# A change to a kernel

A Trainium2 kernel in raw Bass. Each change is traced through the code before it is run; then its result is given, and at the end why.

## The inputs

From the reference program:

~~~python
kernel_name = 'mk_metaformer_d1_conv_nchw768_r4_6ead0f'
~~~

The reference program's inputs, by name, type and shape:

~~~text
x: float32 [8, 192, 16, 16]
L0_conv_Wq: float32 [192, 192]
L0_conv_Wk: float32 [192, 192]
L0_conv_Wv: float32 [192, 192]
L0_conv_Wo_w: float32 [192, 192]
L0_conv_Wo_b: float32 [192]
L0_conv_rel_pos_bias: float32 [12, 225]
L0_conv_rel_coords: int32 [64, 64]
L0_ffn_Ws: float32 [192, 9]
L0_ffn_bs: float32 [9]
L0_ffn_W1: float32 [9, 192, 768]
L0_ffn_b1: float32 [9, 768]
L0_ffn_W2: float32 [9, 768, 192]
L0_ffn_b2: float32 [9, 192]
~~~

## The kernel

This version passes the check below. Parts that the changes do not touch are left out, as marked.

~~~python
from contextlib import ExitStack
import concourse.bass as bass
from concourse import mybir
F32 = mybir.dt.float32
F16 = mybir.dt.float16
I32 = mybir.dt.int32
U32 = mybir.dt.uint32
ALU = mybir.AluOpType
ACT = mybir.ActivationFunctionType
AX = mybir.AxisListType.X
B, C, IMG = 8, 192, 16
WS, NH = 8, 12
HD = C // NH
L = WS * WS
T = 128
NT = B * IMG * IMG // T
TPI = IMG * IMG // T
CH = 96
NE, FF = 9, 768
NF = FF // 128
NR = (NT * T + NE * (T - 1)) // T
TBL = (2 * WS - 1) ** 2
TH = (TBL + 1) // 2
HA = 128 // HD
HC = NH - HA
RC = HC * HD
NP = NH // 2
VW = HD + 1
PASSES = ((0, 0), (0, 1), (1, 0))
SV = 16.0
SF = 64.0
S_SCALE = 1.0 / float(HD) ** 0.5
LC = C - 128
TAIL = 128 - LC
XW = 2 * C + TAIL
KB = LC + 2
ER = 32
HI, MIX, BIAS, LO = range(4)
X_HI, X_LO, X_MIX, X_BIAS = range(4)
PACKED = ((HI, X_HI, 128), (LO, X_HI, 128), (HI, X_LO, 128), (MIX, X_MIX, 128), (BIAS, X_BIAS, KB))
def packed_transposes(pe, bank, rows, ident16):
    for block, col in ((X_HI, 0), (X_LO, C), (X_BIAS, C + 128)):
        pe.transpose(bank[:, block, :], rows[:, col:col + 128], ident16[:, :])
    for half in range(2):
        mm = pe.transpose(bank[half * LC:(half + 1) * LC, X_MIX, :], rows[:, 128:C], ident16[:, :])
    return mm
def to_windows(ap):
    return ap.rearrange("p (w i j) -> p i w j", w=2, j=WS)
def to_raster(ap):
    return ap.rearrange("p (i w j) -> p w i j", w=2, j=WS)
def build(nc, x, Wq, Wk, Wv, Wo_w, Wo_b, rpb, rel, Ws, bs, W1, b1, W2, b2, out):
    xs = nc.dram_tensor("sorted_tokens", (NR * T, 2 * C), F16, kind="Internal").ap()
    ys = nc.dram_tensor("sorted_outputs", (NR * T, C), F32, kind="Internal").ap()
    b1_rows = nc.dram_tensor("b1_rows", (2, NE, FF), F16, kind="Internal").ap()
    bias_by_head = nc.dram_tensor("bias_by_head", (NH, L, L), F32, kind="Internal").ap()
    with ExitStack() as whole:
        def sbw(name, shape, dt):
            return whole.enter_context(nc.sbuf_tensor(name, shape, dt))
        def sem(name):
            return whole.enter_context(nc.semaphore(name))
# ... lines 61 to 63 left out
        w1s = sbw("w1s", [128, NE, 4, FF], F16)
        w1stage = sbw("w1stage", [128, 2, FF], F32)
        w2stage = sbw("w2stage", [128, NF, C], F32)
        b2s = sbw("b2s", [2 * ER, C], F16)
        pid = sbw("pid", [2 * ER, 1], F32)
        w2s = sbw("w2s", [128, NE, 2, NF, C], F16)
# ... lines 70 to 84 left out
def attention(nc, g):
    (ident, ident16, ones16, w1s, w2s,  x2, xhl, xhT, lg, tri, ltm, eio, kio, jio, xs) = (
        g[n] for n in ("ident", "ident16", "ones16", "w1s", "w2s", "x2", "xhl", "xhT",
                       "lg", "tri", "ltm", "eio", "kio", "jio", "xs"))
    b2s, pid, w1stage, w2stage = (g[n] for n in ("b2s", "pid", "w1stage", "w2stage"))
# ... lines 90 to 93 left out
    VB = 4
    XI = 2
    HOT_E, WATT_E = NE - 6, NE - 2
    SB = 3
    HP = 32
    LG = L // 4
    with ExitStack() as ctx:
        def sb(name, shape, dt):
            return ctx.enter_context(nc.sbuf_tensor(name, shape, dt))
        def pb(name, cols, dt=F32):
            return ctx.enter_context(nc.psum_tensor(name, [128, cols], dt))
        def sem(name):
            return ctx.enter_context(nc.semaphore(name))
# ... lines 107 to 132 left out
        HL = L // 2
# ... lines 134 to 170 left out
        tails_ready = sem("tails_ready")
        wt_mm = sem("wt_mm")
        wt_kept = sem("wt_kept")
        small_hi = sem("small_hi")
        small_lo = sem("small_lo")
        hot_ready = sem("hot_ready")
        bias_mm = sem("bias_mm")
        bias_kept = sem("bias_kept")
        bias_stored = sem("bias_stored")
        away_ready = sem("away_ready")
        bias_ready = sem("bias_ready")
        w1_scaled = sem("w1_scaled")
        w2_scaled = sem("w2_scaled")
        w1_hi = sem("w1_hi")
        w1_low0 = sem("w1_low0")
        w1_zeroed = sem("w1_zeroed")
        b1_parked = sem("b1_parked")
        b1_stored = sem("b1_stored")
        w1_lo = sem("w1_lo")
        w2_hi = sem("w2_hi")
        w2_lo = sem("w2_lo")
        xT_mm = sem("xT_mm")
        x_kept = sem("x_kept")
        stat1 = sem("stat1")
        mv1 = sem("mv1")
        rstd1a = sem("rstd1a")
        rstd1 = sem("rstd1")
# ... lines 198 to 228 left out
        xhT_mm = sem("xhT_mm")
        xhT_ready = sem("xhT_ready")
        lg_mm = sem("lg_mm")
        lg_kept = sem("lg_kept")
        PE_PROGRAM = (("x_to_tokens", 0), ("project_values", 1), ("weights_to_keys_1", 4),
                      ("output_projection", 5), ("xh_to_channels", 7), ("project", 1), ("scores_0", 2),
                      ("attend", 4), ("logits", 7), ("normed_to_channels", 0), ("scores_1", 1),
                      ("weights_to_keys_0", 3), ("attended_to_channels", 4))
        ACT_PROGRAM = (("keep_x", 0), ("keep_attendedT", 5), ("v_high", 1), ("weightsT_hi_1", 4), ("split", 0),
                       ("keep_queries", 1), ("keep_xhT", 7), ("exponentials", 3), ("xh_high", 6), ("split", 0),
                       ("keep_normedT", 0), ("weightsT_hi_0", 3))
        DVE_PROGRAM = (("statistics_1", 0), ("weightsT_lo_0", 4), ("v_low", 1), ("weightsT_lo_1", 4),
                       ("residual", 5), ("xh", 6), ("normed", 0), ("head_blocks", 1), ("add_bias_0", 2),
                       ("normalise", 4), ("keep_logits", 7), ("add_bias_1", 1), ("row_max", 2))
        POOL_PROGRAM = (("rstd_1", 0), ("softmax_shift", 3), ("split", 0), ("rstd_2", 5), ("xh_low", 6),
                        ("split", 0))
        STEPS = NT + 1 + max(lag for program in (PE_PROGRAM, ACT_PROGRAM, DVE_PROGRAM, POOL_PROGRAM)
                             for _, lag in program)
        FIRST_SCORES = 1
        QUARTERS = 4 * (NE - 1)
        FIRST_SPLIT = 2
        STEPS = max(STEPS, FIRST_SPLIT + QUARTERS // 2)
        BIAS_BANKS = (p_s[:, 0:512], p_s[:, 512:1024])
        SCORE_COLS = (slice(0, HA * L), slice(HA * L, NH * L))
        WINDOW_HEADS = [(w, h) for w in range(2) for h in range(2)]
        def values(w, h):
            return p_v[w * L:(w + 1) * L, 0:C].rearrange("p (n h d) -> p n h d", n=NP, h=2)[:, :, h, :]
        def stages(step, program, functions, split):
            by_name = {f.__name__: f for f in functions}
            quarter = 2 * (step - FIRST_SPLIT)
            for name, lag in program:
                if name == "split":
                    if 0 <= quarter < QUARTERS:
                        split(quarter // 4, (0, 2, 1, 3)[quarter % 4])
                        quarter += 1
                elif 0 <= step - lag < NT:
                    by_name[name](step - lag)
        def ahead(stage, t, other):
            names = [name for name, _ in PE_PROGRAM]
            lags = dict(PE_PROGRAM)
            n = t + lags[stage] - lags[other] + (names.index(other) < names.index(stage))
            return max(0, min(n, NT))
        block = ctx.enter_context(nc.Block())
        @block.sync
        def _(sp):
            def packed(stage, weights, loaded):
                sp.dma_start(stage[:, HI, :], weights[0:128]).then_inc(loaded, 16)
                for half in range(2):
                    sp.dma_start(stage[half * LC:(half + 1) * LC, MIX, :], weights[128:C]).then_inc(loaded, 16)
            def image(b):
                if b >= XI:
                    sp.wait_ge(xT_mm, TPI * (b - XI + 1))
                sp.dma_start(xin[:, b % XI, :, :],
                             x[b].rearrange("(k c) i j -> c k (i j)", k=2)).then_inc(x_loaded[b % XI], 16)
            def bias_to_queries():
                sp.wait_ge(bias_kept, 2)
                for j in range(4):
                    sp.dma_start(bias_by_head[:, j * LG:(j + 1) * LG, :].rearrange("h l m -> h (l m)"),
                                 bias_rows[HP * j:HP * j + NH, :, :].rearrange("h b c -> h (b c)")
                                 ).then_inc(bias_stored, 16)
                sp.wait_ge(bias_stored, 16 * 4)
                for w in range(2):
                    sp.dma_start(bias[w * L:(w + 1) * L, :].rearrange("l (h m) -> l h m", h=NH),
                                 bias_by_head.rearrange("h l m -> l h m")).then_inc(bias_ready, 16)
# ... lines 293 to 299 left out
            packed(wsr, Ws, small_loaded)
            sp.dma_start(wsr[0:LC, BIAS, :], Ws[128:C]).then_inc(small_loaded, 16)
            for place in (LC, LC + 1):
                sp.dma_start(wsr[place:place + 1, BIAS, :], bs.unsqueeze(0)).then_inc(small_loaded, 16)
            sp.dma_start(b1stage, b1).then_inc(small_loaded, 16)
            for half in range(2):
                sp.dma_start(b2stage[half * ER:half * ER + NE, :], b2).then_inc(small_loaded, 16)
            image(1)
            sp.wait_ge(consts0, 7)
            sp.dma_start(w1s[LC:128, :, BIAS, :], zeros[LC:128, :].unsqueeze(1).to_broadcast([128 - LC, NE, FF])
                         ).then_inc(w1_zeroed, 16)
            for e in range(NE):
                if e >= 1:
                    sp.wait_ge(w1_hi, 2 * e)
                    sp.wait_ge(w1_lo, 2 * e)
                packed(w1stage, W1[e], w1_loaded)
                if e >= 1:
                    sp.wait_ge(w2_hi, 2 * e)
                    sp.wait_ge(w2_lo, 2 * e)
                sp.dma_start(w2stage[:, :, :], W2[e].rearrange("(f p) c -> p f c", p=128)).then_inc(w2_loaded, 16)
                if e + 2 < B:
                    image(e + 2)
                if e == 0:
                    bias_to_queries()
                if e == 0:
                    sp.wait_ge(small_lo, 6)
                    sp.wait_ge(w1_zeroed, 16)
                    sp.dma_start(b1_rows.rearrange("a e f -> e a f"), b1hl).then_inc(b1_parked, 16)
                    sp.wait_ge(b1_parked, 16)
                    for half in range(2):
                        sp.dma_start(w1s[LC + half:LC + half + 1, :, BIAS, :], b1_rows[half:half + 1, :, :]
                                     ).then_inc(b1_stored, 16)
            sp.wait_ge(xs_zeroed, 16)
            sp.wait_ge(b1_stored, 16 * 2)
            sp.wait_ge(w1_loaded, 16 * 3 * NE)
            sp.wait_ge(w2_loaded, 16 * NE)
        @block.gpsimd
        def _(pool):
            pool.memset(ident[:, :], 0.0).then_inc(consts0, 1)
            pool.memset(ident16[:, :], 0.0).then_inc(consts0, 1)
            pool.memset(tri[:, :], 1.0).then_inc(consts0, 1)
            pool.memset(mask[:, :], 1.0).then_inc(consts0, 1)
            pool.memset(ltm[:, :, :], 1.0).then_inc(consts0, 1)
            pool.memset(zeros, 0.0).then_inc(consts0, 1)
            pool.memset(minus_half[:, :], -0.5).then_inc(consts0, 1)
            pool.wait_ge(consts0, 7)
            for m in (ident, ident16):
                pool.affine_select(out=m[:, :], in_=m[:, :], compare_op=ALU.not_equal, fill=1.0, base=0,
# ... lines 348 to 369 left out
            def softmax_shift(t):
                pool.wait_ge(s_max, t + 1)
                s = sc[:, t % SB, :].rearrange("p (h m) -> p h m", h=NH)
                pool.tensor_tensor(s, s, mx[:, t % 2, :].unsqueeze(2).to_broadcast([128, NH, L]),
                                   ALU.subtract).then_inc(s_sub, 1)
            def inverse_deviation(t, ln, eps, ready, shifted, done):
                r = rstd[:, ln, t % 2:t % 2 + 1]
                pool.wait_ge(ready, t + 1)
                pool.tensor_scalar(r, mv[:, ln, t % 2, 1:2], eps, None, ALU.add).then_inc(shifted, 1)
                pool.wait_ge(shifted, t + 1)
                pool.tensor_tensor(r, r, minus_half[:, :], ALU.pow).then_inc(done, 1)
            def rstd_1(t):
                if t >= 2:
                    pool.wait_ge(xn_ready, t - 1)
                inverse_deviation(t, 0, 1e-6, mv1, rstd1a, rstd1)
            def rstd_2(t):
                if t >= 2:
                    pool.wait_ge(xh_ready, t - 1)
                inverse_deviation(t, 1, 1e-5, mv2, rstd2a, rstd2)
            def xh_low(t):
                pool.wait_ge(xh_hi, t + 1)
                pool.tensor_tensor(xhl[:, t, C:2 * C], xhf[:, :], xhl[:, t, 0:C], ALU.subtract
                                   ).then_inc(xh_lo, 1)
            def split_low(e, k):
                if k < 2:
                    pool.wait_ge(w1_hi, 2 * e + k + 1)
                    c = slice(k * FF // 2, (k + 1) * FF // 2)
                    pool.tensor_tensor(w1s[:, e, LO, c], w1stage[:, HI, c], w1s[:, e, HI, c], ALU.subtract
                                       ).then_inc(w1_low0, 1)
                    pool.wait_ge(w1_low0, 2 * e + k + 1)
                    mix = w1s[LC:128, e, MIX, c]
                    pool.tensor_tensor(mix, w1stage[LC:128, MIX, c], mix, ALU.subtract).then_inc(w1_lo, 1)
                    pool.wait_ge(w1_lo, 2 * e + k + 1)
                else:
                    r = slice((k - 2) * NF // 2, (k - 1) * NF // 2)
                    pool.wait_ge(w2_hi, 2 * e + k - 1)
                    pool.tensor_tensor(w2s[:, e, 1, r, :], w2stage[:, r, :], w2s[:, e, 0, r, :], ALU.subtract
                                       ).then_inc(w2_lo, 1)
            for step in range(STEPS):
                if step == 4:
                    pool.dma_start(xs.rearrange("(j p) c -> p j c", p=T),
                                   zeros[:, 0:2 * C].unsqueeze(1).to_broadcast([128, NR, 2 * C])).then_inc(xs_zeroed, 16)
                stages(step, POOL_PROGRAM, (rstd_1, softmax_shift, rstd_2, xh_low), split_low)
        @block.scalar
        def _(act):
            for i in range(2):
                act.dma_start(idx[i], rel.rearrange("l m -> (l m)")[i * HL * L:(i + 1) * HL * L].unsqueeze(0)
                              .to_broadcast([128, HL * L])).then_inc(idx_loaded[i], 16)
            def keep_weights():
                for m, bank in enumerate((p_qk, p_v, p_t[0], p_t[1])):
                    act.wait_ge(wt_mm, m + 1)
                    act.activation(wT[:, :, m * C:(m + 1) * C] if m < 3 else woT[0:CH, :, :],
                                   bank[0:CH, 0:2 * C].rearrange("p (k o) -> p k o", k=2), ACT.Copy,
                                   scale=SV if m == 2 else 1.0).then_inc(wt_kept, 1)
            def keep_table():
                act.wait_ge(tab_mm, 1)
                act.activation(tab16[:, :, 0, 0:NH], p_s[0:TH, 0:2 * NH].rearrange("p (k h) -> p k h", k=2), ACT.Copy
                               ).then_inc(small_hi, 1)
            def small_weights():
                act.wait_ge(small_loaded, 16 * 10)
                act.activation(ws16[:, HI:BIAS + 1, :], wsr[:, :, :], ACT.Copy, scale=SF).then_inc(small_hi, 1)
                act.activation(b2s[:, :], b2stage[:, :], ACT.Copy, scale=SF).then_inc(small_hi, 1)
                act.activation(b1hl[:, 0, :], b1stage, ACT.Copy, scale=SF).then_inc(small_hi, 1)
            def away_from_row():
                act.wait_ge(consts, 1)
                for i in range(2):
                    act.wait_ge(idx_loaded[i], 16)
                    act.activation(away[:, i, :], idx[i], ACT.Identity, bias=minus_row[:, 0:1]
                                   ).then_inc(away_ready, 1)
            def keep_bias():
                act.wait_ge(bias_mm, 1)
                for b, bank in enumerate(BIAS_BANKS):
                    act.activation(bias_rows[:, b, :], bank, ACT.Copy).then_inc(bias_kept, 1)
            def keep_x(t):
                act.wait_ge(xT_mm, t + 1)
                act.activation(x2[:, t, :], p_x[:, 0:C], ACT.Copy).then_inc(x_kept, 1)
            def keep_normedT(t):
                act.wait_ge(xnT_mm, t + 1)
                if t >= 2:
                    act.wait_ge(qk_mm, t - 1)
                    act.wait_ge(v_mm, t - 1)
                act.activation(xnT[:, t % 2, :, :], p_n[0:CH, 0:2 * T].rearrange("p (k n) -> p k n", k=2),
                               ACT.Copy).then_inc(xnT_ready, 1)
            def keep_queries(t):
                act.wait_ge(qk_mm, t + 1)
                if t >= 2:
                    act.wait_ge(s_mm[0], t - 1)
                    act.wait_ge(s_mm[1], t - 1)
                act.activation(q[:, t % 2, :, :], p_qk[:, 0:2 * T].rearrange("p (c n) -> p c n", c=2), ACT.Copy
                               ).then_inc(q_kept, 1)
                if t == 0:
                    keep_bias()
            def v_high(t):
                act.wait_ge(v_mm, t + 1)
                if t >= VB:
                    act.wait_ge(pv_mm, t - VB + 1)
                for w, h in WINDOW_HEADS:
                    act.activation(v2[h * L:(h + 1) * L, t % VB, 0, w, :, h, 0:HD], values(w, h), ACT.Copy
                                   ).then_inc(v_hi, 1)
            def exponentials(t):
                act.wait_ge(s_sub, t + 1)
                act.activation(sc[:, t % SB, :], sc[:, t % SB, :], ACT.Exp).then_inc(p_ready, 1)
            def weightsT_hi(t, h):
                act.wait_ge(pT_mm[h], t + 1)
                if t >= 2:
                    act.wait_ge(pv_mm, t - 1)
                act.activation(pT[:, t % 2, 0, 3 * h:3 * h + 3, :],
                               p_t[h][:, 0:3 * T].rearrange("p (n q) -> p n q", n=3), ACT.Copy).then_inc(pT_hi[h], 1)
            def weightsT_hi_0(t):
                weightsT_hi(t, 0)
            def weightsT_hi_1(t):
                weightsT_hi(t, 1)
            def keep_attendedT(t):
                act.wait_ge(oT_mm, t + 1)
                if t >= 1:
                    act.wait_ge(wo_mm, t)
                act.activation(oT[0:CH, :, :], p_n[0:CH, 0:2 * T].rearrange("p (k n) -> p k n", k=2),
                               ACT.Copy).then_inc(oT_ready, 1)
            def xh_high(t):
                act.wait_ge(xh_ready, t + 1)
                act.activation(xhl[:, t, 0:C], xhf[:, :], ACT.Copy).then_inc(xh_hi, 1)
            def keep_xhT(t):
                act.wait_ge(xhT_mm, t + 1)
                if t == B1_TILE:
                    act.wait_ge(b1_stored, 16 * 2)
                if t == NT - 2:
                    act.wait_ge(xs_zeroed, 16)
                    act.wait_ge(w1_zeroed, 16)
                act.activation(xhT[:, t, :, :], p_n[:, 0:2 * T].bitcast(F16).rearrange("p (b n) -> p b n", b=4),
                               ACT.Copy).then_inc(xhT_ready, 1)
            def split_high(e, k):
                if k < 2:
                    if k == 0:
                        act.wait_ge(w1_loaded, 16 * 3 * (e + 1))
                    c = slice(k * FF // 2, (k + 1) * FF // 2)
                    act.activation(w1stage[:, :, c], w1stage[:, :, c], ACT.Copy, scale=SF).then_inc(w1_scaled, 1)
                    act.wait_ge(w1_scaled, 2 * e + k + 1)
                    act.activation(w1s[0:LC, e, BIAS, c], w1stage[0:LC, MIX, c], ACT.Copy)
                    act.activation(w1s[:, e, HI:MIX + 1, c], w1stage[:, :, c], ACT.Copy).then_inc(w1_hi, 1)
                else:
                    if k == 2:
                        act.wait_ge(w2_loaded, 16 * (e + 1))
                        if e >= HOT_E:
                            act.wait_ge(bias_mm, 1)
                            act.wait_ge(wt_mm, 4)
                    r = slice((k - 2) * NF // 2, (k - 1) * NF // 2)
                    act.activation(w2stage[:, r, :], w2stage[:, r, :], ACT.Copy, scale=SF).then_inc(w2_scaled, 1)
                    act.wait_ge(w2_scaled, 2 * e + k - 1)
                    act.activation(w2s[:, e, 0, r, :], w2stage[:, r, :], ACT.Copy).then_inc(w2_hi, 1)
            away_from_row()
            for step in range(STEPS):
                if step == 1:
                    keep_weights()
                    keep_table()
                if step == 3:
                    small_weights()
                stages(step, ACT_PROGRAM, (keep_x, keep_normedT, keep_queries, v_high, exponentials, weightsT_hi_0,
                                           weightsT_hi_1, keep_attendedT, xh_high, keep_xhT), split_high)
        @block.vector
        def _(dve):
            dve.memset(tab[:, :], 0.0).then_inc(dve_consts, 1)
            dve.memset(wsr[LC:128, BIAS, :], 0.0).then_inc(dve_consts, 1)
            dve.memset(b2stage[:, :], 0.0).then_inc(dve_consts, 1)
            dve.memset(v2[:, :, 0, :, :, :, :], 0.0).then_inc(dve_consts, 1)
            dve.memset(tab16[:, :, :, :], 0.0).then_inc(dve_consts, 1)
            def more_constants():
                dve.memset(v2[:, :, 1, :, :, :, :], 0.0).then_inc(dve_consts, 1)
                dve.memset(oT[CH:CH + 1, 0, :], 1.0).then_inc(dve_consts, 1)
                dve.wait_ge(dve_consts, 7)
                for h in range(2):
                    for w in range(2):
                        dve.memset(v2[64 * h:64 * h + 64, :, 0, w, :, h, HD], SV).then_inc(dve_consts, 1)
            def tails():
                dve.wait_ge(away_ready, 2)
                dve.memset(xhl[:, :, 2 * C:XW], 0.0).then_inc(tails_ready, 1)
                dve.wait_ge(tails_ready, 1)
                dve.memset(xhl[:, :, 2 * C:2 * C + 2], 1.0).then_inc(tails_ready, 1)
            def table_low():
                dve.wait_ge(small_hi, 1)
                dve.tensor_tensor(tab16[:, :, 1, 0:NH], p_s[0:TH, 0:2 * NH].rearrange("p (k h) -> p k h", k=2),
                                  tab16[:, :, 0, 0:NH], ALU.subtract).then_inc(small_lo, 1)
            def small_weights():
                dve.wait_ge(small_hi, 4)
                dve.wait_ge(consts, 1)
                for lo, src, hi in (
                        (ws16[:, LO, :], wsr[:, HI, :], ws16[:, HI, :]),
                        (ws16[LC:128, MIX, :], wsr[LC:128, MIX, :], ws16[LC:128, MIX, :]),
                        (ws16[LC:LC + 1, BIAS, :], wsr[LC:LC + 1, BIAS, :], ws16[LC:LC + 1, BIAS, :]),
                        (b2s[ER:2 * ER, :], b2stage[ER:2 * ER, :], b2s[ER:2 * ER, :]),
                        (b1hl[:, 1, :], b1stage, b1hl[:, 0, :])):
                    dve.scalar_tensor_tensor(out=lo, in0=src, scalar=SF, in1=hi, op0=ALU.mult,
                                             op1=ALU.subtract).then_inc(small_lo, 1)
                dve.tensor_scalar(pid[ER:2 * ER, :], pid[ER:2 * ER, :], float(-ER), None, ALU.add)
            def one_hots():
                for i in range(2):
                    dve.wait_ge(away_ready, i + 1)
                    for k in range(2):
                        dve.tensor_scalar(hot[:, k, i * HL:(i + 1) * HL, :].rearrange("p l m -> p (l m)"),
                                          away[0:TH, i, :], float(k * TH), None, ALU.is_equal).then_inc(hot_ready, 1)
            def normed(t):
                dve.wait_ge(rstd1, t + 1)
                if t >= 1:
                    dve.wait_ge(xnT_mm, t)
                dve.tensor_scalar(xn[:, :], x2[:, t, :], mv[:, 0, t % 2, 0:1], rstd[:, 0, t % 2:t % 2 + 1],
                                  ALU.subtract, ALU.mult).then_inc(xn_ready, 1)
            def statistics_1(t):
                dve.wait_ge(x_kept, t + 1)
                dve.bn_stats(stat[:, 0, t % 2, :], x2[:, t, :]).then_inc(stat1, 1)
                dve.wait_ge(stat1, t + 1)
                dve.bn_aggr(mv[:, 0, t % 2, :], stat[:, 0, t % 2, :]).then_inc(mv1, 1)
            def head_blocks(t):
                dve.wait_ge(qk_mm, t + 1)
                dve.wait_ge(q_kept, t + 1)
# ... lines 583 to 592 left out
            def v_low(t):
                dve.wait_ge(v_hi, 4 * t + 4)
                for w, h in WINDOW_HEADS:
                    hi, lo = (v2[h * L:(h + 1) * L, t % VB, a, w, :, h, 0:HD] for a in range(2))
                    dve.tensor_tensor(lo, values(w, h), hi, ALU.subtract).then_inc(v_lo, 1)
            def add_bias(t, h):
                cols = SCORE_COLS[h]
                if t == 0 and h == FIRST_SCORES:
                    dve.wait_ge(bias_ready, 16 * 2)
                dve.wait_ge(s_mm[h], t + 1)
                if t >= SB:
                    dve.wait_ge(pT_mm[0], t - SB + 1)
                    dve.wait_ge(pT_mm[1], t - SB + 1)
                dve.scalar_tensor_tensor(out=sc[:, t % SB, cols], in0=p_s[:, cols], scalar=S_SCALE,
                                         in1=bias[:, cols], op0=ALU.mult, op1=ALU.add).then_inc(s_biased[h], 1)
            def add_bias_0(t):
                add_bias(t, 0)
            def add_bias_1(t):
                add_bias(t, 1)
            def row_max(t):
                dve.wait_ge(s_biased[0], t + 1)
                dve.wait_ge(s_biased[1], t + 1)
                if t >= 2:
                    dve.wait_ge(s_sub, t - 1)
                dve.tensor_reduce(mx[:, t % 2, :], sc[:, t % SB, :].rearrange("p (h m) -> p h m", h=NH), AX, ALU.max
                                  ).then_inc(s_max, 1)
            def weightsT_lo(t, h):
                dve.wait_ge(pT_hi[h], t + 1)
                if t >= 2:
                    dve.wait_ge(pv_mm, t - 1)
                dve.tensor_tensor(pT[:, t % 2, 1, 3 * h:3 * h + 3, :],
                                  p_t[h][:, 0:3 * T].rearrange("p (n q) -> p n q", n=3),
                                  pT[:, t % 2, 0, 3 * h:3 * h + 3, :], ALU.subtract).then_inc(pT_lo[h], 1)
            def weightsT_lo_0(t):
                weightsT_lo(t, 0)
            def weightsT_lo_1(t):
                weightsT_lo(t, 1)
            def normalise(t):
                dve.wait_ge(pv_mm, t + 1)
                heads = p_v[:, 0:NH * VW].rearrange("p (h d) -> p h d", h=NH)
# ... lines 633 to 638 left out
                dve.tensor_tensor(on[:, :].rearrange("p (h d) -> p h d", h=NH), heads[:, :, 0:HD],
                                  rden[:, :].unsqueeze(2).to_broadcast([128, NH, HD]), ALU.mult).then_inc(o_norm, 1)
            def residual(t):
                dve.wait_ge(wo_mm, t + 1)
                dve.scalar_tensor_tensor(out=x2[:, t, :], in0=p_x[:, 0:C], scalar=1.0, in1=x2[:, t, :],
                                         op0=ALU.mult, op1=ALU.add).then_inc(x2_ready, 1)
                dve.wait_ge(x2_ready, t + 1)
                dve.bn_stats(stat[:, 1, t % 2, :], x2[:, t, :]).then_inc(stat2, 1)
                dve.wait_ge(stat2, t + 1)
                dve.bn_aggr(mv[:, 1, t % 2, :], stat[:, 1, t % 2, :]).then_inc(mv2, 1)
            def xh(t):
                dve.wait_ge(rstd2, t + 1)
                if t >= 1:
                    dve.wait_ge(xh_hi, t)
                    dve.wait_ge(xh_lo, t)
                dve.tensor_scalar(xhf[:, :], x2[:, t, :], mv[:, 1, t % 2, 0:1], rstd[:, 1, t % 2:t % 2 + 1],
                                  ALU.subtract, ALU.mult).then_inc(xh_ready, 1)
            def keep_logits(t):
                dve.wait_ge(lg_mm, t + 1)
                dve.tensor_scalar(lg[:, t, :], p_x[:, 0:NE], 1.0 / SF, None, ALU.mult).then_inc(lg_kept, 1)
            one_hots()
            for step in range(STEPS):
                if step == 1:
                    table_low()
                    more_constants()
                    tails()
                if step == 3:
                    small_weights()
                stages(step, DVE_PROGRAM, (statistics_1, normed, head_blocks, v_low, add_bias_0, add_bias_1, row_max,
                                           weightsT_lo_0, weightsT_lo_1, normalise, residual, xh, keep_logits), None)
        @block.tensor
        def _(pe):
            pe.wait_ge(consts, 1)
            def transpose_weights():
                pe.wait_ge(watt_loaded, 16 * 4)
                for m, bank in enumerate((p_qk, p_v, p_t[0], p_t[1])):
                    for k in range(2):
                        for r in range(2):
                            mm = pe.transpose(bank[0:CH, k * C + r * CH:k * C + (r + 1) * CH],
                                              watt[:, m, r, k * CH:(k + 1) * CH], ident[0:CH, 0:CH])
                    mm.then_inc(wt_mm, 1)
                pe.wait_ge(tab_loaded, 16)
# ... lines 681 to 697 left out
            def bank_read(stage, t, readers):
                for other, read, per_tile in readers:
                    n = ahead(stage, t, other)
                    if n >= 1:
                        pe.wait_ge(read, per_tile * n)
            def x_to_tokens(t):
                b = t // TPI
                pe.wait_ge(x_loaded[b % XI], 16 * (b // XI + 1))
                bank_read("x_to_tokens", t, P_X_READ)
                for k in range(2):
                    cols = xin[:, b % XI, k, (t % TPI) * T:(t % TPI + 1) * T]
                    mm = pe.transpose(p_x[:, k * CH:(k + 1) * CH], cols, ident[0:CH, 0:CH])
                mm.then_inc(xT_mm, 1)
            def normed_to_channels(t):
                pe.wait_ge(xn_ready, t + 1)
                bank_read("normed_to_channels", t, P_N_READ)
                for k in range(2):
                    mm = pe.transpose(to_windows(p_n[0:CH, k * T:(k + 1) * T]), xn[:, k * CH:(k + 1) * CH],
                                      ident[:, :])
                mm.then_inc(xnT_mm, 1)
# ... lines 718 to 731 left out
            def project_values(t):
                pe.wait_ge(xnT_ready, t + 1)
                if t == 0:
                    pe.wait_ge(wt_kept, 4)
                bank_read("project_values", t, P_V_READ)
                for k in range(2):
                    mm = pe.matmul(p_v[:, 0:C], xnT[:, t % 2, k, :], wT[:, k, 2 * C:3 * C],
                                   start=(k == 0), stop=(k == 1))
                mm.then_inc(v_mm, 1)
# ... lines 741 to 752 left out
            def scores_0(t):
                scores(t, 0)
            def scores_1(t):
                scores(t, 1)
            def weights_to_keys(t, h):
                pe.wait_ge(p_ready, t + 1)
                if t >= 1:
                    pe.wait_ge(pT_lo[h], t)
                for n in range(3):
                    pair = 3 * h + n
                    mm = pe.transpose(p_t[h][:, n * T:(n + 1) * T],
                                      sc[:, t % SB, pair * 2 * L:(pair + 1) * 2 * L], ident[:, :])
                mm.then_inc(pT_mm[h], 1)
            def weights_to_keys_0(t):
                weights_to_keys(t, 0)
            def weights_to_keys_1(t):
                weights_to_keys(t, 1)
# ... lines 770 to 781 left out
            def attended_to_channels(t):
                pe.wait_ge(o_norm, t + 1)
                bank_read("attended_to_channels", t, P_N_READ)
                for k in range(2):
                    mm = pe.transpose(to_raster(p_n[0:CH, k * T:(k + 1) * T]), on[:, k * CH:(k + 1) * CH],
                                      ident[:, :])
                mm.then_inc(oT_mm, 1)
            def output_projection(t):
                pe.wait_ge(oT_ready, t + 1)
                bank_read("output_projection", t, P_X_READ)
                for k in range(2):
                    mm = pe.matmul(p_x[:, 0:C], oT[0:CH + 1 - k, k, :], woT[0:CH + 1 - k, k, :],
                                   start=(k == 0), stop=(k == 1))
                mm.then_inc(wo_mm, 1)
            def xh_to_channels(t):
                pe.wait_ge(xh_lo, t + 1)
                bank_read("xh_to_channels", t, P_N_READ)
                if t == 0:
                    pe.wait_ge(tails_ready, 2)
                bank = p_n[:, 0:2 * T].bitcast(F16).rearrange("p (b n) -> p b n", b=4)
                packed_transposes(pe, bank, xhl[:, t, :], ident16).then_inc(xhT_mm, 1)
            def logits(t):
                pe.wait_ge(xhT_ready, t + 1)
                bank_read("logits", t, P_X_READ)
                if t == 0:
                    pe.wait_ge(small_lo, 6)
                for n, (w, b, rows) in enumerate(PACKED):
                    mm = pe.matmul(p_x[:, 0:NE], xhT[0:rows, t, b, :], ws16[0:rows, w, :], start=(n == 0),
                                   stop=(n == len(PACKED) - 1))
                mm.then_inc(lg_mm, 1)
            P_X_READ = (("x_to_tokens", x_kept, 1), ("output_projection", x2_ready, 1), ("logits", lg_kept, 1))
            P_N_READ = (("normed_to_channels", xnT_ready, 1), ("attended_to_channels", oT_ready, 1),
                        ("xh_to_channels", xhT_ready, 1))
            P_V_READ = (("project_values", v_lo, 4), ("attend", o_norm, 1))
# ... lines 816 to 821 left out
def experts(nc, g):
# ... lines 823 to 826 left out
    b2s, pid, w1stage, w2stage = (g[n] for n in ("b2s", "pid", "w1stage", "w2stage"))
    HF = NF // 2
    YB, GB, FB = 4, 7, 4
    FIRST = NT // 2 + 1
    TILES = ([("common", t) for t in range(FIRST)] + [("routed", j) for j in range(NR)]
             + [("common", t) for t in range(FIRST, NT)])
    N = len(TILES)
    MIX_STEP = FIRST + NR + 3
    def common_at(t):
        return t if t < FIRST else t + NR
    def routed_at(j):
        return FIRST + j
    def next_routed(n):
        return TILES[n + 1][1] if n + 1 < N and TILES[n + 1][0] == "routed" else None
    def mixes(step):
        first = 3 * (step - MIX_STEP)
        if step < MIX_STEP or step > N:
            return range(0)
        return range(min(first, NT), NT if step == N else min(first + 3, NT))
    with ExitStack() as ctx:
        def sb(name, shape, dt):
            return ctx.enter_context(nc.sbuf_tensor(name, shape, dt))
        def pb(name):
            return ctx.enter_context(nc.psum_tensor(name, [128, 512], F32))
        def sem(name):
            return ctx.enter_context(nc.semaphore(name))
# ... lines 853 to 906 left out
        def _(pool):
            e = NE - 1
            def last_expert(half):
                c = slice(half * FF // 2, (half + 1) * FF // 2)
                r = slice(half * NF // 2, (half + 1) * NF // 2)
                pool.wait_ge(last_hi, 2 * half + 2)
                pool.tensor_tensor(w1s[:, e, LO, c], w1stage[:, HI, c], w1s[:, e, HI, c], ALU.subtract
                                   ).then_inc(last_lo, 1)
                pool.tensor_tensor(w2s[:, e, 1, r, :], w2stage[:, r, :], w2s[:, e, 0, r, :], ALU.subtract
                                   ).then_inc(last_lo, 1)
                pool.wait_ge(last_lo, 3 * half + 2)
                if half == 1:
                    pool.wait_ge(scattered, 16 * NT)
                mix = w1s[LC:128, e, MIX, c]
                pool.tensor_tensor(mix, w1stage[LC:128, MIX, c], mix, ALU.subtract).then_inc(last_lo, 1)
                pool.wait_ge(last_lo, 3 * half + 3)
            last_expert(0)
            pool.wait_ge(slots_ready, 1)
            for t in range(NT):
                pool.indirect_dma_start(out=xs, out_offset=bass.IndirectOffsetOnAxis(ap=slot[:, t:t + 1], axis=0),
                                        in_=xhl[:, t, 0:2 * C], in_offset=None
                                        ).then_inc(scattered, 16)
            last_expert(1)
            for i in range(YB):
                pool.wait_ge(y_stored[i], 16 * len(range(i, NR, YB)))
            for t in range(NT):
                if t >= GB:
                    pool.wait_ge(mixed, t - GB + 1)
                pool.indirect_dma_start(out=sel[:, t % GB, :], out_offset=None, in_=ys,
                                        in_offset=bass.IndirectOffsetOnAxis(ap=slot[:, t:t + 1], axis=0)
                                        ).then_inc(gathered[t % GB], 16)
        @block.sync
        def _(sp):
            def load(j):
                if j >= YB:
                    sp.wait_ge(tokT_mm, j - YB + 1)
                sp.dma_start(tok[:, j % YB, 0:2 * C], xs[j * T:(j + 1) * T, :]).then_inc(tok_loaded[j % YB], 16)
            sp.wait_ge(scattered, 16 * NT)
            for j in range(YB):
                load(j)
            for j in range(NR):
                if j + YB < NR:
                    load(j + YB)
                sp.wait_ge(y_kept, routed_at(j) + 1)
                sp.dma_start(ys[j * T:(j + 1) * T, :], yo[:, j % YB, :]).then_inc(y_stored[j % YB], 16)
            for b in range(B):
                sp.wait_ge(fin_kept, TPI * (b + 1))
                sp.dma_start(out[b].rearrange("(k c) i j -> c k (i j)", k=2), outc[:, b % 2, :, :]
                             ).then_inc(out_stored[b % 2], 16)
            for i in range(2):
                sp.wait_ge(out_stored[i], 16 * B // 2)
        @block.scalar
        def _(act):
            def hidden(n):
                for h in range(2):
                    act.wait_ge(h_mm[h], n + 1)
                    if n >= 2:
                        act.wait_ge(h_lo[h], n - 1)
                        act.wait_ge(y_mm, n - 1)
                    act.activation(hp[:, n % 2, 0, HF * h:HF * h + HF, :],
                                   p_h[n % 2][h][:, 0:HF * T].rearrange("p (f t) -> p f t", f=HF), ACT.Gelu,
                                   scale=1.0 / SF).then_inc(h_hi[h], 1)
                    act.activation(hf[:, n % 2, h, :], p_h[n % 2][h][:, 0:HF * T], ACT.Gelu, scale=1.0 / SF
                                   ).then_inc(h_act[h], 1)
            def tokens(j):
                act.wait_ge(tokT_mm, j + 1)
                if j >= 2:
                    act.wait_ge(h_mm[1], routed_at(j - 2) + 1)
                act.activation(tokT[:, j % 2, :, :], p_k[:, 0:2 * T].bitcast(F16).rearrange("p (b n) -> p b n", b=4),
                               ACT.Copy).then_inc(tokT_ready, 1)
            def keep_result(t):
                b = t // TPI
                act.wait_ge(fin_mm, t + 1)
                if b >= 2 and t % TPI == 0:
                    act.wait_ge(out_stored[b % 2], 16 * (b // 2))
                act.activation(outc[:, b % 2, :, (t % TPI) * T:(t % TPI + 1) * T],
                               p_f[t % 2][0:CH, 0:2 * T].rearrange("p (k n) -> p k n", k=2), ACT.Copy
                               ).then_inc(fin_kept, 1)
            def last_expert(half):
                e = NE - 1
                c = slice(half * FF // 2, (half + 1) * FF // 2)
                act.activation(w1stage[:, :, c], w1stage[:, :, c], ACT.Copy, scale=SF).then_inc(last_scaled, 1)
                act.wait_ge(last_scaled, 2 * half + 1)
                act.activation(w1s[0:LC, e, BIAS, c], w1stage[0:LC, MIX, c], ACT.Copy)
                act.activation(w1s[:, e, HI:MIX + 1, c], w1stage[:, :, c], ACT.Copy).then_inc(last_hi, 1)
                r = slice(half * NF // 2, (half + 1) * NF // 2)
                act.activation(w2stage[:, r, :], w2stage[:, r, :], ACT.Copy, scale=SF).then_inc(last_scaled, 1)
                act.wait_ge(last_scaled, 2 * half + 2)
                act.activation(w2s[:, e, 0, r, :], w2stage[:, r, :], ACT.Copy).then_inc(last_hi, 1)
            act.wait_ge(ex_in, 1)
            act.activation(ex[:, :, :], ex[:, :, :], ACT.Exp).then_inc(ex_out, 1)
            for n in range(N + 2):
                j = next_routed(n)
                if j is not None:
                    tokens(j)
                if n == 0:
                    last_expert(0)
                if n < N:
                    hidden(n)
                if n == 2:
                    last_expert(1)
                for t in mixes(n - 1):
                    keep_result(t)
        @block.vector
        def _(dve):
# ... lines 1012 to 1017 left out
            def link(ins):
                links[0] += 1
                ins.then_inc(chain, 1)
                dve.wait_ge(chain, links[0])
            def by_expert(column):
                return column.unsqueeze(2).to_broadcast([128, NT, NE])
            def over_tiles(row):
                return row.unsqueeze(1).to_broadcast([128, NT, NE])
            top, total, expert, slotf = (r16[:, i, :] for i in range(4))
            def choose_experts():
                link(dve.tensor_reduce(top, lg[:, :, :], AX, ALU.max))
                link(dve.tensor_tensor(lg[:, :, :], lg[:, :, :], by_expert(top), ALU.subtract))
                dve.tensor_copy(ex[:, :, :], lg[:, :, :]).then_inc(ex_in, 1)
                link(dve.tensor_scalar(cand[:, :, :], lg[:, :, :], 0.0, float(NE), ALU.is_lt, ALU.mult))
                link(dve.tensor_tensor(cand[:, :, :], cand[:, :, :], over_tiles(eio[:, :]), ALU.add))
                link(dve.tensor_reduce(expert, cand[:, :, :], AX, ALU.min))
                dve.tensor_tensor(oh[:, :, :], over_tiles(eio[:, :]), by_expert(expert), ALU.is_equal
                                  ).then_inc(oh_ready, 1)
            def probabilities():
                dve.wait_ge(ex_out, 1)
                link(dve.tensor_reduce(total, ex[:, :, :], AX, ALU.add))
                link(dve.reciprocal(pmax[:, :], total))
                link(dve.tensor_scalar(omp[:, :], pmax[:, :], -1.0 / SF, 1.0 / SF, ALU.mult, ALU.add))
# ... lines 1041 to 1058 left out
            def tile_experts():
                passed = big[0:2 * ER, 0:NR * NE].rearrange("p (j e) -> p j e", e=NE)
                link(dve.tensor_tensor(passed, end[0:2 * ER, :].unsqueeze(1).to_broadcast([2 * ER, NR, NE]),
                                       jio[:, :].unsqueeze(2).to_broadcast([2 * ER, NR, NE]), ALU.is_le))
                link(dve.tensor_reduce(ejf[:, 0, :], passed, AX, ALU.add))
                link(dve.tensor_scalar(ejf[:, 1, :], ejf[:, 0, :], float(NE - 1), None, ALU.min))
                link(dve.tensor_copy(etile[:, :], ejf[0:1, 1, :]))
                dve.tensor_scalar(ohe[:, :], ejf[:, 1, :], pid[:, 0:1], None, ALU.is_equal)
            def weights_1(j):
                e = dve.value_load(etile[0:1, j:j + 1], min_val=0, max_val=NE - 1)
                if j == 0:
                    dve.wait_ge(last_lo, 6)
                if j >= 2:
                    dve.wait_ge(h_mm[1], routed_at(j - 2) + 1)
                dve.tensor_copy(w1d[:, j % 2, :, :], w1s[:, e, :, :]).then_inc(w1_copied, 1)
                return e
            def weights_2(j, e):
                if j >= 2:
                    dve.wait_ge(y_mm, routed_at(j - 2) + 1)
                dve.tensor_copy(ohd[:, j % 2, :], ohe[:, j:j + 1].to_broadcast([2 * ER, T]))
                dve.tensor_copy(w2d[:, j % 2, :, :, :], w2s[:, e, :, :, :]).then_inc(w2_copied, 1)
            def hidden_lo(n):
                for h in range(2):
                    dve.wait_ge(h_act[h], n + 1)
                    if n >= 2:
                        dve.wait_ge(y_mm, n - 1)
                    dve.tensor_tensor(hp[:, n % 2, 1, HF * h:HF * h + HF, :],
                                      hf[:, n % 2, h, :].rearrange("p (f t) -> p f t", f=HF),
                                      hp[:, n % 2, 0, HF * h:HF * h + HF, :], ALU.subtract).then_inc(h_lo[h], 1)
            def keep_y(n):
                kind, i = TILES[n]
# ... lines 1090 to 1098 left out
            def mix(t):
                dve.wait_ge(gathered[t % GB], 16 * (t // GB + 1))
                dve.wait_ge(y_kept, common_at(t) + 1)
                if t >= FB:
                    dve.wait_ge(fin_mm, t - FB + 1)
                dve.scalar_tensor_tensor(out=fin[:, t % FB, :], in0=sel[:, t % GB, :], scalar=pmax[:, t:t + 1],
                                         in1=x2[:, t, :], op0=ALU.mult, op1=ALU.add).then_inc(mixed, 1)
# ... lines 1106 to 1126 left out
            def tokens(j):
                pe.wait_ge(tok_loaded[j % YB], 16 * (j // YB + 1))
                if j >= 1:
                    pe.wait_ge(tokT_ready, j)
                bank = p_k[:, 0:2 * T].bitcast(F16).rearrange("p (b n) -> p b n", b=4)
                packed_transposes(pe, bank, tok[:, j % YB, :], ident16).then_inc(tokT_mm, 1)
# ... lines 1133 to 1180 left out
            def result_to_channels(t):
                pe.wait_ge(mixed, t + 1)
                if t >= 2:
                    pe.wait_ge(fin_kept, t - 1)
                elif t == 1:
                    pe.wait_ge(tokT_ready, NR)
                for k in range(2):
                    mm = pe.transpose(p_f[t % 2][0:CH, k * T:(k + 1) * T], fin[:, t % FB, k * CH:(k + 1) * CH],
                                      ident[:, :])
                mm.then_inc(fin_mm, 1)
# ... lines 1191 to 1205 left out
_INS = ['x', 'L0_conv_Wq', 'L0_conv_Wk', 'L0_conv_Wv', 'L0_conv_Wo_w', 'L0_conv_Wo_b', 'L0_conv_rel_pos_bias',
        'L0_conv_rel_coords', 'L0_ffn_Ws', 'L0_ffn_bs', 'L0_ffn_W1', 'L0_ffn_b1', 'L0_ffn_W2', 'L0_ffn_b2']
_OUTS = [((B, C, IMG, IMG), 'float32')]
def kernel(**inputs):
# ... lines 1210 to 1215 left out
    for name in _INS:
        a = _np.ascontiguousarray(inputs[name])
        arrays[f"in_{name}_dram"] = a
        args.append(nc.dram_tensor(f"in_{name}_dram", a.shape, _mybir.dt.from_np(a.dtype), kind="ExternalInput").ap())
    for i, (shape, dtype) in enumerate(_OUTS):
        dt = _mybir.dt.from_np(_np.dtype(dtype))
        args.append(nc.dram_tensor(f"out_{i}_dram", shape, dt, kind="ExternalOutput").ap())
# ... lines 1223 to 1227 left out
~~~

## The check

Each version is built for the chip and then run in the instruction-level simulator with its race detector on. The run must end, and the outputs must be finite and agree with the reference within bounds. A version can fail by a data race, a semaphore race, a deadlock, NaN or inf, wrong values, a read of memory that it has not written, or a refusal by the build. The simulator fills memory that was never written with NaN and refuses most reads of bytes that still belong to an earlier tile. The race detector takes semaphore waits and drains, with what follows from them, as order. Queue order serves between TensorE's matmuls and transposes, except in the row-tile case below; on another engine it does not order a compute instruction's write after an earlier compute instruction's read, whatever the distance. It also counts as data races, when nothing orders them, two engines on one PSUM bank and 32-partition quadrant, reads included; two matmuls from different row tiles of one tiling mode into one bank and quadrant; and two Pool instructions in which different Q7 cores both read or both write the same 16 partitions, the cores being counted from each operand's start partition. A wait on an engine's compute instruction covers its earlier compute instructions. Most reads of SBUF or PSUM bytes last written under another tensor's name are refused, padding included.

## Change 1, to the kernel above

~~~diff
--- before.py
+++ after.py
@@ -180,9 +180,9 @@
         away_ready = sem("away_ready")
         bias_ready = sem("bias_ready")
         w1_scaled = sem("w1_scaled")
-        w2_scaled = sem("w2_scaled")
+        tail_copied = sem("tail_copied")
+        w1_mix_lo = sem("w1_mix_lo")
         w1_hi = sem("w1_hi")
-        w1_low0 = sem("w1_low0")
         w1_zeroed = sem("w1_zeroed")
         b1_parked = sem("b1_parked")
         b1_stored = sem("b1_stored")
@@ -238,8 +238,8 @@
                        ("keep_queries", 1), ("keep_xhT", 7), ("exponentials", 3), ("xh_high", 6), ("split", 0),
                        ("keep_normedT", 0), ("weightsT_hi_0", 3))
         DVE_PROGRAM = (("statistics_1", 0), ("weightsT_lo_0", 4), ("v_low", 1), ("weightsT_lo_1", 4),
-                       ("residual", 5), ("xh", 6), ("normed", 0), ("head_blocks", 1), ("add_bias_0", 2),
-                       ("normalise", 4), ("keep_logits", 7), ("add_bias_1", 1), ("row_max", 2))
+                       ("residual", 5), ("split", 0), ("xh", 6), ("normed", 0), ("head_blocks", 1), ("add_bias_0", 2),
+                       ("normalise", 4), ("keep_logits", 7), ("add_bias_1", 1), ("row_max", 2), ("split", 0))
         POOL_PROGRAM = (("rstd_1", 0), ("softmax_shift", 3), ("split", 0), ("rstd_2", 5), ("xh_low", 6),
                         ("split", 0))
         STEPS = NT + 1 + max(lag for program in (PE_PROGRAM, ACT_PROGRAM, DVE_PROGRAM, POOL_PROGRAM)
@@ -312,6 +312,8 @@
                 if e >= 1:
                     sp.wait_ge(w1_hi, 2 * e)
                     sp.wait_ge(w1_lo, 2 * e)
+                    sp.wait_ge(w1_mix_lo, 2 * e)
+                    sp.dma_start(w1s[0:LC, e - 1, BIAS, :], w1s[0:LC, e - 1, MIX, :]).then_inc(tail_copied, 16)
                 packed(w1stage, W1[e], w1_loaded)
                 if e >= 1:
                     sp.wait_ge(w2_hi, 2 * e)
@@ -332,6 +334,7 @@
             sp.wait_ge(xs_zeroed, 16)
             sp.wait_ge(b1_stored, 16 * 2)
             sp.wait_ge(w1_loaded, 16 * 3 * NE)
+            sp.wait_ge(tail_copied, 16 * (NE - 1))
             sp.wait_ge(w2_loaded, 16 * NE)
         @block.gpsimd
         def _(pool):
@@ -392,19 +395,10 @@
                                    ).then_inc(xh_lo, 1)
             def split_low(e, k):
                 if k < 2:
-                    pool.wait_ge(w1_hi, 2 * e + k + 1)
+                    pool.wait_ge(w1_scaled, 2 * e + k + 1)
                     c = slice(k * FF // 2, (k + 1) * FF // 2)
                     pool.tensor_tensor(w1s[:, e, LO, c], w1stage[:, HI, c], w1s[:, e, HI, c], ALU.subtract
-                                       ).then_inc(w1_low0, 1)
-                    pool.wait_ge(w1_low0, 2 * e + k + 1)
-                    mix = w1s[LC:128, e, MIX, c]
-                    pool.tensor_tensor(mix, w1stage[LC:128, MIX, c], mix, ALU.subtract).then_inc(w1_lo, 1)
-                    pool.wait_ge(w1_lo, 2 * e + k + 1)
-                else:
-                    r = slice((k - 2) * NF // 2, (k - 1) * NF // 2)
-                    pool.wait_ge(w2_hi, 2 * e + k - 1)
-                    pool.tensor_tensor(w2s[:, e, 1, r, :], w2stage[:, r, :], w2s[:, e, 0, r, :], ALU.subtract
-                                       ).then_inc(w2_lo, 1)
+                                       ).then_inc(w1_lo, 1)
             for step in range(STEPS):
                 if step == 4:
                     pool.dma_start(xs.rearrange("(j p) c -> p j c", p=T),
@@ -502,10 +496,9 @@
                     if k == 0:
                         act.wait_ge(w1_loaded, 16 * 3 * (e + 1))
                     c = slice(k * FF // 2, (k + 1) * FF // 2)
-                    act.activation(w1stage[:, :, c], w1stage[:, :, c], ACT.Copy, scale=SF).then_inc(w1_scaled, 1)
-                    act.wait_ge(w1_scaled, 2 * e + k + 1)
-                    act.activation(w1s[0:LC, e, BIAS, c], w1stage[0:LC, MIX, c], ACT.Copy)
-                    act.activation(w1s[:, e, HI:MIX + 1, c], w1stage[:, :, c], ACT.Copy).then_inc(w1_hi, 1)
+                    act.activation(w1s[:, e, HI:MIX + 1, c], w1stage[:, :, c], ACT.Copy, scale=SF).then_inc(w1_hi, 1)
+                    act.wait_ge(w1_hi, 2 * e + k + 1)
+                    act.activation(w1stage[:, HI, c], w1stage[:, HI, c], ACT.Copy, scale=SF).then_inc(w1_scaled, 1)
                 else:
                     if k == 2:
                         act.wait_ge(w2_loaded, 16 * (e + 1))
@@ -513,9 +506,7 @@
                             act.wait_ge(bias_mm, 1)
                             act.wait_ge(wt_mm, 4)
                     r = slice((k - 2) * NF // 2, (k - 1) * NF // 2)
-                    act.activation(w2stage[:, r, :], w2stage[:, r, :], ACT.Copy, scale=SF).then_inc(w2_scaled, 1)
-                    act.wait_ge(w2_scaled, 2 * e + k - 1)
-                    act.activation(w2s[:, e, 0, r, :], w2stage[:, r, :], ACT.Copy).then_inc(w2_hi, 1)
+                    act.activation(w2s[:, e, 0, r, :], w2stage[:, r, :], ACT.Copy, scale=SF).then_inc(w2_hi, 1)
             away_from_row()
             for step in range(STEPS):
                 if step == 1:
@@ -653,6 +644,19 @@
                     dve.wait_ge(xh_lo, t)
                 dve.tensor_scalar(xhf[:, :], x2[:, t, :], mv[:, 1, t % 2, 0:1], rstd[:, 1, t % 2:t % 2 + 1],
                                   ALU.subtract, ALU.mult).then_inc(xh_ready, 1)
+            def split_low(e, k):
+                if k < 2:
+                    dve.wait_ge(w1_hi, 2 * e + k + 1)
+                    c = slice(k * FF // 2, (k + 1) * FF // 2)
+                    mix = w1s[LC:128, e, MIX, c]
+                    dve.scalar_tensor_tensor(out=mix, in0=w1stage[LC:128, MIX, c], scalar=SF, in1=mix, op0=ALU.mult,
+                                             op1=ALU.subtract).then_inc(w1_mix_lo, 1)
+                else:
+                    r = slice((k - 2) * NF // 2, (k - 1) * NF // 2)
+                    dve.wait_ge(w2_hi, 2 * e + k - 1)
+                    dve.scalar_tensor_tensor(out=w2s[:, e, 1, r, :], in0=w2stage[:, r, :], scalar=SF,
+                                             in1=w2s[:, e, 0, r, :], op0=ALU.mult, op1=ALU.subtract
+                                             ).then_inc(w2_lo, 1)
             def keep_logits(t):
                 dve.wait_ge(lg_mm, t + 1)
                 dve.tensor_scalar(lg[:, t, :], p_x[:, 0:NE], 1.0 / SF, None, ALU.mult).then_inc(lg_kept, 1)
@@ -665,7 +669,7 @@
                 if step == 3:
                     small_weights()
                 stages(step, DVE_PROGRAM, (statistics_1, normed, head_blocks, v_low, add_bias_0, add_bias_1, row_max,
-                                           weightsT_lo_0, weightsT_lo_1, normalise, residual, xh, keep_logits), None)
+                                           weightsT_lo_0, weightsT_lo_1, normalise, residual, xh, keep_logits), split_low)
         @block.tensor
         def _(pe):
             pe.wait_ge(consts, 1)
~~~

### Trace

1. The hunks, in order.
 - Semaphores: `w2_scaled` and `w1_low0` go; `tail_copied` and `w1_mix_lo` come. The count stays the same.
 - DVE_PROGRAM: two `("split", 0)` entries, one after `residual`, one after `row_max`.
 - sync: for e ≥ 1, a wait `w1_mix_lo, 2 * e` and a DMA from `w1s[0:LC, e-1, MIX]` to `w1s[0:LC, e-1, BIAS]`, on `tail_copied`.
 - sync tail: a wait `tail_copied, 16 * (NE - 1)`.
 - Pool `split_low`: keeps only the HI remainder of W1, now waiting on `w1_scaled` and incrementing `w1_lo`.
 - ACT `split_high`, W1: writes HI and MIX straight from the raw stage with scale SF, then scales only stage HI in place; the BIAS copy goes.
 - ACT `split_high`, W2: writes `w2s[:, e, 0]` directly with scale SF.
 - DVE gains `split_low`, for the MIX tail (partitions 64 to 127) and the W2 remainder; `stages` receives it in place of None.

2. Do the removed names survive anywhere? The printed uses of `w1_low0` and `w2_scaled` all sat in removed lines. The omitted bodies are not guessed at.

3. Which quarter does each engine run? LC = 64, NE = 9, QUARTERS = 32, FIRST_SPLIT = 2, and `(0, 2, 1, 3)[quarter % 4]`. Step 2 gives e=0 k=0 then k=2; step 3 gives k=1 then k=3; step 16 gives e=7 k=0, k=2; step 17 gives e=7 k=1, k=3. The first slot is always W1 and the second always W2. DVE now has two slots per step like ACT and Pool, so the counter agrees. Pool's second slot calls a function that does nothing for k ≥ 2.

4. Semaphore values for W1: ACT increments `w1_hi` and `w1_scaled` once per half, reaching 2 after expert 0, 8 after expert 3, 16 after expert 7. Pool waits `w1_scaled, 2 * e + k + 1`: 1, 2, then 15, 16. DVE waits `w1_hi` at the same numbers. `w1_lo` and `w1_mix_lo` each reach 16, and sync's last wait at e=8 asks for 16. Each has a single incrementing engine, so different increments cannot meet one wait.

5. Is the in-place scaling of stage HI ordered after its raw read? ACT's first activation reads `w1stage[:, :, c]`; `act.wait_ge(w1_hi, 2 * e + k + 1)` sits before the writing activation. That wait gives the order which the queue alone is not credited with.

6. Does DVE need the stage MIX scaled, and could ACT alter it under DVE? The in-place write now names `w1stage[:, HI, c]` only. DVE reads `w1stage[LC:128, MIX, c]`, raw, and multiplies by `scalar=SF`. The result is 64·W − hi, the former value, since 64 is a power of two. Pool subtracts hi from the scaled HI, and its wait on `w1_scaled` also covers the earlier `w1_hi` activation.

7. Can sync overwrite the stage early? For e=1 it waits `w1_hi` 2 (ACT's raw reads), `w1_lo` 2 (Pool's reads; Pool had waited for `w1_scaled` 2, so ACT's in-place write is behind it too) and `w1_mix_lo` 2 (DVE's reads). At e=8 all three are 16. Every accessor of `w1stage` is covered.

8. W2: ACT reads raw `w2stage`, scales into `w2s[:, e, 0, r]`, increments `w2_hi`. DVE waits `w2_hi, 2 * e + k - 1`: k=2 gives 2e+1, k=3 gives 2e+2, matching ACT's order. It computes raw·64 − hi and increments `w2_lo`. Sync waits both at 2e before reloading. For e ≥ HOT_E = 3, ACT first waits `bias_mm` and `wt_mm`; DVE's later write follows through `w2_hi`. Nothing here is left unordered.

9. The tail DMA. Source rows 0 to 63 of MIX for expert e−1 were written by ACT under `w1_hi` 2e, which sync waits for. DVE's in-place MIX write covers rows 64 to 127, disjoint. Destination rows 0 to 63 of BIAS do not meet the zeroing rows (`LC:128`) or the b1 rows (64, 65). Experts 0 to 7 are copied at e = 1 to 8; expert 8's rows are still written by ACT in `last_expert`. Both sides are SBUF, F16, 64 partitions by 768 contiguous elements, without cast or transpose, so an SP issue is legal.

10. Is `tail_copied`, shared by up to eight DMAs, read in an ambiguous way? The Trainium skill warns that two DMAs in flight on one semaphore can fill an intermediate count. The only wait is for 128, the full total of eight, so no partial count is trusted.

11. Does that wait, on sync alone, order the experts' reads of BIAS? In the experts ACT reads `w1stage` of expert 8 in `last_expert(0)` with only `ex_in` before it, while the load's `w1_loaded` 16·27 is awaited on sync alone. The passing code therefore orders the phases at the block's end, and the copies stand behind the same point.

12. Deadlock through DVE's new waits? In step s the first DVE split needs ACT's first split of step s, after `keep_x`, `keep_attendedT`, `v_high` and `weightsT_hi_1`. Those need PE work whose DVE inputs are `residual(s-6)`, `keep_logits(s-8)`, `normalise(s-5)`, `v_low(s-2)` and `weightsT_lo_1(s-5)`, all of step s−1, so there is no return to DVE step s. The second DVE split needs ACT's second split, after `xh_high(s-6)`, which needs DVE `xh(s-6)`; that comes after the first DVE split and before the second. No cycle.

13. Through sync: `w1_loaded` for e is wanted by ACT at step 2+2e; its sync waits are met by splits of step 1+2e. W2[e] is wanted in the second slot of step 2+2e and needs `w2_lo` 2e from the end of DVE step 1+2e. For e=0, sync stalls on `small_lo` 6, made by DVE at the start of step 3; step 2's splits need only W1[0] and W2[0], both issued before that stall. `image(2)` is also issued before it, needing `xT_mm` 2. `image(3)`, issued at e=1, is first wanted at step 6. This runs through.

14. Pool cores: the MIX subtract at partition 64 is gone from this phase with its two waits. The printed Pool compute instructions in the step loop start at partition 0, so each core keeps its own 16 partitions.

15. DVE operand legality: `scalar_tensor_tensor` with F32 in0, F16 in1, immediate SF is already used in `small_weights`. Both SBUF inputs start at partition 64 for MIX, and at 0 for W2. The Trainium skill's Vector hang needs two SBUF inputs in different quadrants, so neither instruction is such an A. `out=mix, in1=mix` overlap exactly, and `tensor_tensor`-like two-source reads have no split-half mode to disturb this.

16. Values: MIX holds hi in rows 0 to 63 and lo in rows 64 to 127, BIAS rows 0 to 63 hold the same hi, and LO holds the HI block's remainder. These are the old contents. `last_expert` scales raw stages itself, and W1[8] and W2[8] are still raw.

17. Weighing: no fault was met. The riskiest new access is the SBUF-to-SBUF copy into BIAS, ordered at its source by `sp.wait_ge(w1_hi, 2 * e)` and at its end by `sp.wait_ge(tail_copied, 16 * (NE - 1))`. Some risk remains in unprinted aliases of `w1s` and `w2s`. The forecast is that the version passes.

Verdict before the run: it passes the check (chance of passing: 88 in 100).

### Result

The version passed the check. It also gave the right result on a Trainium2 chip.

## Why change 1 passed

A near version deadlocked:

~~~text
DeadlockException: Deadlock detected!
simulate(): machine quiescent with 8 timeline(s) still parked — deadlock:
  Core 0: SP waits for ACT, ACT waits for PE, PE waits for DVE, DVE waits for SP.
  Core 0: SP is stuck at I-79 (DMACopy, kernel.py:325): w1_hi (Sem128) is 1 and must be >= 2. ACT I-543 (Activation, kernel.py:501) would add 1, but comes 10 instructions after I-530, where ACT is stuck; 14 more instructions would add to it.
  Core 0: ACT is stuck at I-530 (EventSemaphore, just before kernel.py:447): xnT_mm (Sem142) is 2 and must be >= 3. PE I-2128 (Matmult, kernel.py:721) would add 1, but comes 2 instructions after I-2126, where PE is stuck; 13 more instructions would add to it.
[cut]
~~~

From that version to this one:

~~~diff
--- before.py
+++ after.py
@@ -314,4 +314,5 @@
                     sp.wait_ge(w1_lo, 2 * e)
                     sp.wait_ge(w1_mix_lo, 2 * e)
+                    sp.dma_start(w1s[0:LC, e - 1, BIAS, :], w1s[0:LC, e - 1, MIX, :]).then_inc(tail_copied, 16)
                 packed(w1stage, W1[e], w1_loaded)
                 if e >= 1:
@@ -321,7 +322,4 @@
                 if e + 2 < B:
                     image(e + 2)
-                if e < NE - 1:
-                    sp.wait_ge(w1_hi, 2 * e + 2)
-                    sp.dma_start(w1s[0:LC, e, BIAS, :], w1s[0:LC, e, MIX, :]).then_inc(tail_copied, 16)
                 if e == 0:
                     bias_to_queries()
~~~

The easiest place to break was the position of sync's wait for a whole expert's `w1_hi`. Expert 0's second W1 half (k=1) is an ACT split of step 3. DVE passes step 1 only when `add_bias_1(0)` has `bias_ready` 32, which sync issues in `bias_to_queries()` at e=0. Here sync waits `sp.wait_ge(w1_hi, 2 * e)` and copies expert e-1's tail at e=1, after that call.

The near version waited `sp.wait_ge(w1_hi, 2 * e + 2)` at e=0, just before `bias_to_queries()`. Its message shows SP stuck with `w1_hi` at 1, needing 2; ACT stuck in `keep_normedT(2)` (`xnT_mm` 2, needs 3), still in step 2 and ahead of the I-543 that would increment; then PE on DVE and DVE on SP. The last two pairs are cut: likely `normed_to_channels(2)` lacks `normed(2)`, and DVE stands in step 1 at `bias_ready`.

The deciding rule comes from the code: a queue must not wait for work that itself needs a later instruction of that queue. The copy's source is complete at e=1, and `sp.wait_ge(tail_copied, 16 * (NE - 1))` asks for 128, the full count of eight copies.

The trace in hindsight. Steps 9 and 13 decide: the copy sits behind `w1_hi` 2e, and the waits at e are met by splits of step 1+2e, so for e=1 by those of steps 2 and 3. Step 13 has a gap: for e=0 it names the stall on `small_lo` 6 but passes over the earlier `bias_to_queries()`, on which DVE's step 1 depends, the very edge of the near deadlock. Step 12 follows DVE to ACT and PE without that edge to sync. The pass settles step 17's doubt about unprinted aliases for the simulator, and the separate chip run gave the right result. Step 11's phase order rests on the block's end together with sync's printed waits for `w1_loaded` and `tail_copied` before it.

To carry over. When a DMA with a new wait is added to an issuing queue's loop, list every later instruction of that queue that other engines need before they can make the awaited increment, one-time transfers such as a bias load included.
